# Placement of the quantiser's turns among the convolution products, and the point in the schedule where the attention-weighted side columns are copied

A Trainium2 kernel in raw Bass, reviewed for correctness before it was run.

## The reference

~~~python
import numpy as np
import jax
import jax.numpy as jnp
def _softmax(x, axis=-1):
    return jax.nn.softmax(x, axis=axis)
def _gelu(x):
    return jax.nn.gelu(x, approximate=True)
def _silu(x):
    return jax.nn.silu(x)
def _sigmoid(x):
    return jax.nn.sigmoid(x)
def _layernorm(x, axis=-1, eps=1e-05):
    m = jnp.mean(x, axis=axis, keepdims=True)
    v = jnp.var(x, axis=axis, keepdims=True)
    return (x - m) / jnp.sqrt(v + eps)
def _scatter_add(tgt, idx, src, axis=0):
    return tgt.at[idx].add(src)
def _segment_sum(src, seg, n):
    return jax.ops.segment_sum(src, seg, n)
kernel_name = 'mk_conv_preact_d2_conv_nhwc64_r2_232b6f'
def setup_inputs(seed: int=0):
    np.random.seed(seed)
    _w = jnp.asarray
    def _rec_inputs():
        import jax
        import jax.numpy as jnp
        _gk = jax.random.key(seed)
        x = -0.000125 + 0.9999 * jax.random.normal(jax.random.fold_in(_gk, 1), (8, 128, 128, 32), jnp.float32)
        return x
    x = _rec_inputs()
    def _L0_conv_setup():
        import jax, jax.numpy as jnp
        import numpy as np
        LEAK = 0.3
        BN_EPS = 0.001
        def _conv(x, w, b, dil=1):
            y = jax.lax.conv_general_dilated(x, w, window_strides=(1, 1), padding='SAME', rhs_dilation=(dil, dil), dimension_numbers=('NHWC', 'HWIO', 'NHWC'))
            return y + b
        def _lrelu(x):
            return jnp.where(x >= 0, x, LEAK * x)
        def _dwt_haar(x):
            a = x[:, ::2, ::2, :]
            b = x[:, ::2, 1::2, :]
            c = x[:, 1::2, ::2, :]
            d = x[:, 1::2, 1::2, :]
            LL = (a + b + c + d) * 0.5
            LH = (c + d - a - b) * 0.5
            HL = (b + d - a - c) * 0.5
            HH = (a - b - c + d) * 0.5
            return (LL, LH, HL, HH)
        def _idwt_haar(LL, LH, HL, HH):
            a = (LL - LH - HL + HH) * 0.5
            b = (LL - LH + HL - HH) * 0.5
            c = (LL + LH - HL - HH) * 0.5
            d = (LL + LH + HL + HH) * 0.5
            B, h, w, C = LL.shape
            top = jnp.stack([a, b], axis=3).reshape(B, h, 2 * w, C)
            bot = jnp.stack([c, d], axis=3).reshape(B, h, 2 * w, C)
            return jnp.stack([top, bot], axis=2).reshape(B, 2 * h, 2 * w, C)
        key = jax.random.key(seed)
        ks = jax.random.split(key, 32)
        B, H, W, C, F = (8, 128, 128, 32, 32)
        s = 0.05
        def nrm(k, shape, scale=s):
            return jax.random.normal(k, shape, jnp.float32) * scale
        inp = {'x': jax.random.normal(ks[0], (B, H, W, C), jnp.float32), 'w15': nrm(ks[1], (5, 5, 3 * C, F)), 'b15': nrm(ks[2], (F,)), 'w25': nrm(ks[3], (5, 5, F, F)), 'b25': nrm(ks[4], (F,)), 'w13': nrm(ks[5], (3, 3, 3 * C, F)), 'b13': nrm(ks[6], (F,)), 'w23': nrm(ks[7], (3, 3, F, F)), 'b23': nrm(ks[8], (F,)), 'w12': nrm(ks[9], (2, 2, 3 * C, F)), 'b12': nrm(ks[10], (F,)), 'w22': nrm(ks[11], (2, 2, F, F)), 'b22': nrm(ks[12], (F,)), 'wd1': nrm(ks[13], (3, 3, F, F)), 'bd1': nrm(ks[14], (F,)), 'wd2': nrm(ks[15], (3, 3, F, F)), 'bd2': nrm(ks[16], (F,)), 'wd3': nrm(ks[17], (3, 3, F, F)), 'bd3': nrm(ks[18], (F,)), 'wca': nrm(ks[19], (1, 1, F, 3 * C)), 'bca': nrm(ks[20], (3 * C,)), 'wcb': nrm(ks[21], (3, 3, 4 * C, F)), 'bcb': nrm(ks[22], (F,)), 'bn_gamma': jnp.ones((F,), jnp.float32) + nrm(ks[23], (F,)), 'bn_beta': nrm(ks[24], (F,)), 'bn_mean': nrm(ks[25], (F,)), 'bn_var': jnp.ones((F,), jnp.float32) + jax.random.uniform(ks[26], (F,), jnp.float32) * 0.1, 'whf': nrm(ks[27], (1, 1, 3 * C, C)), 'bhf': nrm(ks[28], (C,))}
        return inp
    _L0_conv_all = _L0_conv_setup()
    _L0_conv_in = {k: v for k, v in _L0_conv_all.items() if k in ('w15', 'b15', 'w25', 'b25', 'w13', 'b13', 'w23', 'b23', 'w12', 'b12', 'w22', 'b22', 'wd1', 'bd1', 'wd2', 'bd2', 'wd3', 'bd3', 'wca', 'bca', 'wcb', 'bcb', 'bn_gamma', 'bn_beta', 'bn_mean', 'bn_var', 'whf', 'bhf')}
    del _L0_conv_all
    def _L1_conv_setup():
        import jax, jax.numpy as jnp
        import numpy as np
        key = jax.random.key(seed)
        k1, k2 = jax.random.split(key)
        x = jax.random.normal(k1, (32, 32, 32, 32), dtype=jnp.float32)
        codebook = jax.random.normal(k2, (512, 32), dtype=jnp.float32) * 0.1
        return {'x': x, 'codebook': codebook}
    _L1_conv_all = _L1_conv_setup()
    _L1_conv_in = {k: v for k, v in _L1_conv_all.items() if k in ('codebook',)}
    del _L1_conv_all
    return {'x': x, 'L0_conv_w15': _L0_conv_in['w15'], 'L0_conv_b15': _L0_conv_in['b15'], 'L0_conv_w25': _L0_conv_in['w25'], 'L0_conv_b25': _L0_conv_in['b25'], 'L0_conv_w13': _L0_conv_in['w13'], 'L0_conv_b13': _L0_conv_in['b13'], 'L0_conv_w23': _L0_conv_in['w23'], 'L0_conv_b23': _L0_conv_in['b23'], 'L0_conv_w12': _L0_conv_in['w12'], 'L0_conv_b12': _L0_conv_in['b12'], 'L0_conv_w22': _L0_conv_in['w22'], 'L0_conv_b22': _L0_conv_in['b22'], 'L0_conv_wd1': _L0_conv_in['wd1'], 'L0_conv_bd1': _L0_conv_in['bd1'], 'L0_conv_wd2': _L0_conv_in['wd2'], 'L0_conv_bd2': _L0_conv_in['bd2'], 'L0_conv_wd3': _L0_conv_in['wd3'], 'L0_conv_bd3': _L0_conv_in['bd3'], 'L0_conv_wca': _L0_conv_in['wca'], 'L0_conv_bca': _L0_conv_in['bca'], 'L0_conv_wcb': _L0_conv_in['wcb'], 'L0_conv_bcb': _L0_conv_in['bcb'], 'L0_conv_bn_gamma': _L0_conv_in['bn_gamma'], 'L0_conv_bn_beta': _L0_conv_in['bn_beta'], 'L0_conv_bn_mean': _L0_conv_in['bn_mean'], 'L0_conv_bn_var': _L0_conv_in['bn_var'], 'L0_conv_whf': _L0_conv_in['whf'], 'L0_conv_bhf': _L0_conv_in['bhf'], 'L1_conv_codebook': _L1_conv_in['codebook']}
def reference(x, L0_conv_w15, L0_conv_b15, L0_conv_w25, L0_conv_b25, L0_conv_w13, L0_conv_b13, L0_conv_w23, L0_conv_b23, L0_conv_w12, L0_conv_b12, L0_conv_w22, L0_conv_b22, L0_conv_wd1, L0_conv_bd1, L0_conv_wd2, L0_conv_bd2, L0_conv_wd3, L0_conv_bd3, L0_conv_wca, L0_conv_bca, L0_conv_wcb, L0_conv_bcb, L0_conv_bn_gamma, L0_conv_bn_beta, L0_conv_bn_mean, L0_conv_bn_var, L0_conv_whf, L0_conv_bhf, L1_conv_codebook):
    import jax
    import jax.numpy as jnp
    def _L0_conv_ref(x, w15, b15, w25, b25, w13, b13, w23, b23, w12, b12, w22, b22, wd1, bd1, wd2, bd2, wd3, bd3, wca, bca, wcb, bcb, bn_gamma, bn_beta, bn_mean, bn_var, whf, bhf):
        import jax, jax.numpy as jnp
        import numpy as np
        LEAK = 0.3
        BN_EPS = 0.001
        def _conv(x, w, b, dil=1):
            y = jax.lax.conv_general_dilated(x, w, window_strides=(1, 1), padding='SAME', rhs_dilation=(dil, dil), dimension_numbers=('NHWC', 'HWIO', 'NHWC'))
            return y + b
        def _lrelu(x):
            return jnp.where(x >= 0, x, LEAK * x)
        def _dwt_haar(x):
            a = x[:, ::2, ::2, :]
            b = x[:, ::2, 1::2, :]
            c = x[:, 1::2, ::2, :]
            d = x[:, 1::2, 1::2, :]
            LL = (a + b + c + d) * 0.5
            LH = (c + d - a - b) * 0.5
            HL = (b + d - a - c) * 0.5
            HH = (a - b - c + d) * 0.5
            return (LL, LH, HL, HH)
        def _idwt_haar(LL, LH, HL, HH):
            a = (LL - LH - HL + HH) * 0.5
            b = (LL - LH + HL - HH) * 0.5
            c = (LL + LH - HL - HH) * 0.5
            d = (LL + LH + HL + HH) * 0.5
            B, h, w, C = LL.shape
            top = jnp.stack([a, b], axis=3).reshape(B, h, 2 * w, C)
            bot = jnp.stack([c, d], axis=3).reshape(B, h, 2 * w, C)
            return jnp.stack([top, bot], axis=2).reshape(B, 2 * h, 2 * w, C)
        LL, LH, HL, HH = _dwt_haar(x)
        hf = jnp.concatenate([LH, HL, HH], axis=-1)
        x1 = _lrelu(_conv(_lrelu(_conv(hf, w15, b15)), w25, b25))
        x2 = _lrelu(_conv(_lrelu(_conv(hf, w13, b13)), w23, b23))
        x3 = _lrelu(_conv(_lrelu(_conv(hf, w12, b12)), w22, b22))
        added = x1 + x2 + x3
        y = _lrelu(_conv(added, wd1, bd1, dil=2))
        y = _lrelu(_conv(y, wd2, bd2, dil=2))
        y = _lrelu(_conv(y, wd3, bd3, dil=2))
        alpha = jax.nn.sigmoid(_conv(y, wca, bca))
        phf = alpha * hf
        ll_exp = jnp.concatenate([LL, phf], axis=-1)
        z = _conv(ll_exp, wcb, bcb)
        z = (z - bn_mean) * jax.lax.rsqrt(bn_var + BN_EPS) * bn_gamma + bn_beta
        pLL = z * jax.nn.sigmoid(z)
        phf2 = _conv(phf, whf, bhf)
        return _idwt_haar(pLL, phf2, HL, HH)
    def _L1_conv_ref(x, codebook):
        import jax, jax.numpy as jnp
        import numpy as np
        b, h, w, d = x.shape
        xf = x.reshape(b * h * w, d)
        x_sq = jnp.sum(xf ** 2, axis=1, keepdims=True)
        c_sq = jnp.sum(codebook ** 2, axis=1)
        dot = xf @ codebook.T
        dists = x_sq - 2.0 * dot + c_sq
        idx = jnp.argmin(dists, axis=1)
        vq = codebook[idx]
        return vq.reshape(b, h, w, d)
    def _gn(v, G=32, eps=1e-05):
        B_, H_, W_, C_ = v.shape
        g = v.reshape(B_, H_, W_, G, C_ // G)
        m = jnp.mean(g, axis=(1, 2, 4), keepdims=True)
        s = jnp.var(g, axis=(1, 2, 4), keepdims=True)
        return ((g - m) / jnp.sqrt(s + eps)).reshape(v.shape)
    def _ln_c(v, eps=1e-06):
        m = jnp.mean(v, axis=-1, keepdims=True)
        s = jnp.var(v, axis=-1, keepdims=True)
        return (v - m) / jnp.sqrt(s + eps)
    def _ln_t(v, eps=1e-05):
        m = jnp.mean(v, axis=-1, keepdims=True)
        s = jnp.var(v, axis=-1, keepdims=True)
        return (v - m) / jnp.sqrt(s + eps)
    def _to_tokens(v):
        B_, H_, W_, C_ = v.shape
        return v.reshape(B_, H_ * W_, C_)
    def _from_tokens(t, like):
        return t.reshape(like.shape)
    x = x + _L0_conv_ref(_gn(x), L0_conv_w15, L0_conv_b15, L0_conv_w25, L0_conv_b25, L0_conv_w13, L0_conv_b13, L0_conv_w23, L0_conv_b23, L0_conv_w12, L0_conv_b12, L0_conv_w22, L0_conv_b22, L0_conv_wd1, L0_conv_bd1, L0_conv_wd2, L0_conv_bd2, L0_conv_wd3, L0_conv_bd3, L0_conv_wca, L0_conv_bca, L0_conv_wcb, L0_conv_bcb, L0_conv_bn_gamma, L0_conv_bn_beta, L0_conv_bn_mean, L0_conv_bn_var, L0_conv_whf, L0_conv_bhf)
    x = x + _L1_conv_ref(_gn(x), L1_conv_codebook)
    return x
_drawn_inputs = setup_inputs
def setup_inputs(seed=0):
    import zlib
    import numpy as np
    out = dict(_drawn_inputs(seed))
    spreads = {}
    factors = {'L0_conv_w15': 5.424,
     'L0_conv_b15': 8.0,
     'L0_conv_w25': 5.206,
     'L0_conv_b25': 33.268,
     'L0_conv_w13': 8.0,
     'L0_conv_b13': 8.0,
     'L0_conv_w23': 8.0,
     'L0_conv_b23': 34.042,
     'L0_conv_w12': 8.0,
     'L0_conv_b12': 8.0,
     'L0_conv_w22': 8.0,
     'L0_conv_b22': 38.919,
     'L0_conv_wd1': 4.736,
     'L0_conv_bd1': 64.0,
     'L0_conv_wd2': 3.904,
     'L0_conv_bd2': 200.0,
     'L0_conv_wd3': 3.922,
     'L0_conv_bd3': 200.0,
     'L0_conv_wca': 3.748,
     'L0_conv_bca': 200.0,
     'L0_conv_bcb': 6.033,
     'L0_conv_bn_gamma': 34.486,
     'L0_conv_bn_beta': 4.373,
     'L0_conv_bn_mean': 4.624,
     'L0_conv_bn_var': 200.0,
     'L0_conv_bhf': 3.228}
    for name, (base, spread) in spreads.items():
        noise = np.random.default_rng([zlib.crc32(name.encode()), seed]).standard_normal(out[name].shape)
        drawn = base * np.exp(spread * noise) if base else spread * noise
        out[name] = jnp.asarray(drawn.astype(out[name].dtype))
    for name, factor in factors.items():
        out[name] = (out[name] * factor).astype(out[name].dtype)
    return out
~~~

## The kernel before

This version passed the check below.

Parts that the change does not touch are left out, as marked.

~~~python
import numpy as np
import concourse.bass as bass
from concourse import mybir
from concourse.alu_op_type import AluOpType as ALU
from contextlib import ExitStack
ACT = mybir.ActivationFunctionType
F32 = mybir.dt.float32
F32R = mybir.dt.float32r
U32 = mybir.dt.uint32
P = 128
IMAGES, HEIGHT, WIDTH, CH = 8, 128, 128, 32
CODES = 512
ROWS = HEIGHT // 2
COLS = WIDTH // 2
BLK = 4
JN = COLS // BLK
PAD = 2
RP = ROWS + 2 * PAD
HALF = JN // 2
MAP = JN * ROWS
XCHUNKS = 8
CW = WIDTH // XCHUNKS * CH
SIDE_LL = 3
TILES = WIDTH
JTILES = TILES // JN
CTILES = TILES // XCHUNKS
XTURN = 10
LEAD, REAR = 9, 13
BANKS = 4
PARTS = 3
STACKED = 16 * PARTS * BLK
KST = PARTS * CH + 2
LEAK = 0.3
PRIMED = 1
GN_EPS, BN_EPS = 1e-5, 1e-3
LL, HL, LH, HH = range(4)
BANDS = (LH, HL, HH)
CONVS = {
# ... lines 39 to 42 left out
    "w23": (1, (-1, 0, 1), (-1, 0, 1)),
    "w22": (1, (0, 1), (0, 1)),
    "wd1": (1, (-2, 0, 2), (-2, 0, 2)),
    "wd2": (1, (-2, 0, 2), (-2, 0, 2)),
    "wd3": (1, (-2, 0, 2), (-2, 0, 2)),
    "wca": (3, (0,), (0,)),
    "wcb": (4, (-1, 0, 1), (-1, 0, 1)),
    "whf": (3, (0,), (0,)),
}
OWN, EDGE, LEFT, RIGHT = range(4)
KINDS = {"w15": (OWN, EDGE), "w13": (OWN, LEFT, RIGHT), "w25": (OWN, EDGE), "w12": (OWN, RIGHT),
         "w23": (OWN, EDGE), "w22": (OWN, EDGE), "wd1": (OWN, EDGE), "wd2": (OWN, EDGE), "wd3": (OWN, EDGE),
         "wca": (OWN,), "wcb": (OWN, LEFT, RIGHT), "whf": (OWN,)}
PACKED = {"w23": ((-1, False), (0, True)), "w22": ((0, True),)}
def row_offsets(name, kind):
# ... lines 58 to 60 left out
def maps_of(name, kind):
    return range(CONVS[name][0] if kind in (OWN, EDGE) else 1)
def weight_slots():
    slots, first = {}, {}
# ... lines 65 to 72 left out
SLOTS, FIRST = weight_slots()
NW = FIRST["end"]
ORDER = ["w15", "w13", "w25", "w12", "w23", "w22", "wd1", "wd2", "wd3"]
GROUP = {}
# ... lines 77 to 82 left out
for _n in ("whf", "wcb"):
    for _h in range(2):
        GROUP[_n, _h] = len(GROUP)
NG = len(GROUP)
RING = 4
assert NG % RING == 0
COL = {n: i for i, n in enumerate(["b15", "b13", "b12", "b25", "b23", "b22", "bd1", "bd2", "bd3", "bca0", "bca1",
                                   "bca2", "bcb", "bn_gamma", "bn_beta", "bn_mean", "bn_var", "bhf"])}
def bank_turns():
    turns = []
    for c in range(XCHUNKS):
        turns.append(("ychunk", c))
        for t in range(c * CTILES, (c + 1) * CTILES):
            if t % CTILES == XTURN:
                turns.append(("xchunk", c))
            if t == TILES - 4:
                turns.append(("mean1",))
            if t == TILES - 2:
                turns.append(("var1",))
            turns.append(("tile", t))
    return turns
TURNS = bank_turns()
BANK = {x: i % BANKS for i, x in enumerate(TURNS)}
RUN_ENDS = [x[1] for x, y in zip(TURNS, TURNS[1:] + [("end",)]) if x[0] == "tile" and y[0] not in ("tile", "ychunk")]
def make_plan():
    plan = []
    for n in ORDER:
        for kind in KINDS[n]:
            for half in range(2):
                for m in maps_of(n, kind):
                    for ky in range(len(row_offsets(n, kind))):
                        plan.append(("mm", n, half, m, kind, ky))
    for m in range(3):
        for half in range(2):
            plan.append(("mm", "wca", half, m, OWN, 0))
    for m in range(4):
        if m == 3:
            plan += [("mm", "whf", half, 2, OWN, 0) for half in range(2)]
        for half in range(2):
            for ky in range(3):
                plan.append(("mm", "wcb", half, m, OWN, ky))
        if m in (1, 2):
            plan += [("mm", "whf", half, m - 1, OWN, 0) for half in range(2)]
        plan.append(("cbmap", m))
    for half in range(2):
        for kind in (LEFT, RIGHT):
            for ky in range(3):
                plan.append(("mm", "wcb", half, 0, kind, ky))
    at = {LEAD: [("mean2",)], LEAD + 4: [("var2",)], LEAD + 8: [("bias2",)], LEAD + 10: [("side",)]}
    places = [i for i in range(LEAD + 12, len(plan) - REAR)
              if not (plan[i][1] in ("w22", "wd1", "wd2", "wd3") and plan[i][4] != OWN)]
    for k, x in enumerate(TURNS):
        at.setdefault(places[k * len(places) // len(TURNS)], []).append(x)
    out = []
    for i, x in enumerate(plan):
        out += at.get(i, [])
        out.append(x)
    return out
PLAN = make_plan()
MAKER = {"w25": "w15", "w23": "w13", "w22": "w12", "wd2": "wd1", "wd3": "wd2", "wca": "wd3"}
LEAKY = ORDER
HAS_EDGE = ["w15", "w13", "w12", "wd1", "wd2"]
def last_products():
    seen = {}
    for i, x in enumerate(PLAN):
        if x[0] == "mm":
            key = ("wca", x[3], x[2]) if x[1] == "wca" else (x[1], x[2])
            seen.setdefault(key, []).append(i)
    return {k: (v[0], v[-1]) for k, v in seen.items()}
SPAN = last_products()
MAP_DONE = [max(j for j in range(i) if PLAN[j][0] == "mm") for i, x in enumerate(PLAN) if x[0] == "cbmap"]
EDGES = ((slice(0, P // 2), slice(1, JN), slice(0, JN - 1)),
         (slice(P // 2, P), slice(0, JN - 1), slice(1, JN)))
SIDES = ((0, slice(P - CH, P), slice(0, JN - 1), slice(1, JN)),
         (1, slice(0, CH), slice(1, JN), slice(0, JN - 1)))
def wait(eng, sem, value):
    if not isinstance(value, int) or value > 0:
        eng.wait_ge(sem, value)
def wait_apart(eng, sem, value, passed):
    wait(eng, sem, value)
    eng.sem_inc(passed, 1)
def conv_vq_kernel(nc, x, weights, params, codes4, codebook, ident, group_mean, part_mask, out):
    ctx = ExitStack()
    with ctx:
        def sb(name, shape, dt=F32):
            return ctx.enter_context(nc.sbuf_tensor(name, shape, dt))
        def sem(name):
            return ctx.enter_context(nc.semaphore(name))
        w_sb = sb("w_sb", [P, NW, P])
        prm = sb("prm", [P, len(COL)])
        idn = sb("idn", [P, P])
        gmean = sb("gmean", [P, P])
        pmask = sb("pmask", [P, 4])
        cb4 = sb("cb4", [P, CODES])
        cbs = sb("cbs", [P, CODES])
        factors = sb("factors", [P, P])
        cst = sb("cst", [P, CODES], F32R)
        yh = sb("yh", [P, 2, 2, P], F32R)
        yl = sb("yl", [P, 2, 2, P], F32R)
        yst = sb("yst", [P, 2, BLK, 2, P], F32R)
        xnat = sb("xnat", [P, 2, CW])
        xord = sb("xord", [P, 2, CW])
        xt = sb("xt", [P, 2, 2, 2, 2, ROWS])
        sd = sb("sd", [P, 2, 2, 2, ROWS])
        chigh = xt[:, 0].rearrange("p w j e i -> p (w j e i)").bitcast(F32R)
        brest = sd[:, :].rearrange("p s j e i -> p (s j e i)")
        bands = [sb(f"bands{i}", [P, 2, JN, 2, ROWS]) for i in range(2)]
        hf = [[sb(f"hf{m}{k}", [P, JN, RP]) for k in range(2)] for m in range(3)]
        lln = sb("lln", [P, JN, RP])
        side = [sb(f"side{k}", [P, JN, RP]) for k in range(2)]
        ha = [sb(f"ha{k}", [P, JN, RP]) for k in range(2)]
        hb = [sb(f"hb{k}", [P, JN, RP]) for k in range(2)]
        br = [sb(f"br{m}", [P, JN, ROWS]) for m in range(3)]
        z = sb("z", [P, 2, HALF, ROWS])
        hsum = sb("hsum", [P, JN, ROWS])
        ync = sb("ync", [P, 2, CW])
        vqc = sb("vqc", [P, 2, CW])
# ... lines 200 to 222 left out
        ring = [ctx.enter_context(nc.psum_tensor(f"ring{i}", [P, HALF, ROWS], F32)) for i in range(RING)]
        score = [ctx.enter_context(nc.psum_tensor(f"score{i}", [P, CODES], F32)) for i in range(4)]
# ... lines 225 to 247 left out
        s_sum = sem("s_sum")
        s_phf = sem("s_phf")
        s_pside = sem("s_pside")
        s_cbmap = sem("s_cbmap")
        s_band = sem("s_band")
# ... lines 253 to 275 left out
        LEAKY_TILE = {"w15": ha, "w13": hb, "w12": ha, "wd1": ha, "wd2": hb, "wd3": ha}
# ... lines 277 to 279 left out
        def rounds(eng, body):
# ... lines 281 to 285 left out
            body(IMAGES, 0, False, True, False)
        def own(tile, half, rows=slice(PAD, PAD + ROWS)):
            return tile[:, half * HALF:(half + 1) * HALF, rows]
        def raw(par, slot):
            return bands[par][:, slot // 2, :, slot % 2, :]
        @block.sync
        def _(sp):
            def load(b, k):
                wait(sp, s_xord, XCHUNKS * b + k - 1)
                for e in range(2):
                    sp.dma_start(xnat[e * ROWS:(e + 1) * ROWS, k % 2, :],
                                 xv[b, e, :, k * CW:(k + 1) * CW] if isinstance(b, int) else
                                 xv[bass.ds(b, 1), e, :, k * CW:(k + 1) * CW].rearrange("b i n -> (b i) n")
                                 ).then_inc(s_x[k % 2], 16)
            def store(v, c):
                sp.wait_ge(s_add, PRIMED + XCHUNKS * v + c + 1)
                for e in range(2):
                    sp.dma_start(ov[v, e, :, c * CW:(c + 1) * CW] if isinstance(v, int) else
                                 ov[bass.ds(v, 1), e, :, c * CW:(c + 1) * CW].rearrange("b i n -> (b i) n"),
                                 vqc[e * ROWS:(e + 1) * ROWS, c % 2, :]).then_inc(s_store[c % 2], 16)
            for dst, src in ((idn, ident), (gmean, group_mean), (prm, params), (cb4, codes4), (pmask, part_mask)):
                sp.dma_start(dst[:, :], src[:, :]).then_inc(s_const, 16)
            for k in range(XCHUNKS):
                load(0, k)
            def stack(v, j):
# ... lines 311 to 313 left out
                for k, part in enumerate((yh, yl, yh)):
                    for g in range(BLK):
                        sp.dma_start(yst[k * CH:(k + 1) * CH, j % 2, g].bitcast(F32),
                                     part[g * CH:(g + 1) * CH, j % 2].bitcast(F32)).then_inc(s_yst[j % 2], 16)
            def body(b, par, conv, quant, nxt):
                early = 4 if quant else XCHUNKS
                if nxt:
# ... lines 321 to 335 left out
        def _(pe):
            def transpose4(dst, src, last):
                for n in range(4):
                    t = nc.tensor.transpose(dst[:, n * P:(n + 1) * P], src(n), idn[:, :])
                t.then_inc(last, 1)
            def bank_free(v, turn, quant, nxt):
# ... lines 342 to 359 left out
            def xchunk(b, k, bank):
                pe.wait_ge(s_xord, XCHUNKS * b + k + 1)
                transpose4(score[bank], lambda n: xord[:, k % 2, n * P:(n + 1) * P], s_xT)
            def combine(which, src, bank, ready, n, done):
                pe.wait_ge(ready, n + 1)
                nc.tensor.matmul(score[bank][:, 0:1], gmean[:, :], src, start=True, stop=True).then_inc(done, 1)
            def mean(which, n, bank):
                combine(which, mv[which][:, 0:1], bank, s_agg[which], n, s_mean[which])
# ... lines 368 to 385 left out
            def source(n, m, kind):
                if kind in (LEFT, RIGHT):
                    return side[kind - LEFT]
                if n == "wcb" and m == 0:
                    return lln
                if n == "wcb":
                    return hf[m - 1][0]
                if n in ("w15", "w13", "w12", "whf"):
                    return hf[m][kind]
                return {"w25": ha, "w23": hb, "w22": ha, "wd1": hb, "wd2": ha, "wd3": hb, "wca": ha}[n][kind]
            def inputs_ready(b, n, half, m, kind):
                if n == "w15" and half == 0:
# ... lines 398 to 400 left out
                elif n in MAKER and m == 0:
                    if kind == 0:
                        pe.wait_ge(s_leaky, len(LEAKY) * 2 * b + GROUP[MAKER[n], half] + 1)
                    elif half == 0:
                        pe.wait_ge(s_edge, len(HAS_EDGE) * b + HAS_EDGE.index(MAKER[n]) + 1)
                elif n == "wd1":
                    if kind == 0:
                        pe.wait_ge(s_sum, 2 * b + half + 1)
                    elif half == 0:
                        pe.wait_ge(s_yedge, b + 1)
                elif n == "wcb":
                    if kind != OWN:
                        if kind == LEFT and half == 0:
                            pe.wait_ge(s_pside, b + 1)
                    elif m == 0:
                        if half == 0:
                            pe.wait_ge(s_lln, b + 1)
                    else:
                        pe.wait_ge(s_phf, 6 * b + 2 * (m - 1) + half + 1)
                elif n == "whf" and m == 2:
                    pe.wait_ge(s_phf, 6 * b + 2 * m + half + 1)
            def product(i, b, n, half, m, kind, ky, seen):
                key = ("wca", m, half) if n == "wca" else (n, half)
                first, last = SPAN[key]
                g = GROUP[key]
                if i == first:
                    wait(pe, s_free, NG * b + g - (RING - 1))
                if (n, half, m, kind) not in seen:
                    seen.add((n, half, m, kind))
                    if isinstance(b, int) and b == 0 and ("w", n) not in seen:
                        seen.add(("w", n))
                        pe.wait_ge(s_w[n], 16)
                    inputs_ready(b, n, half, m, kind)
                di = row_offsets(n, kind)[ky]
                t = nc.tensor.matmul(ring[g % RING][:, :, :], w_sb[:, SLOTS[n, m, kind, ky], :],
                                     own(source(n, m, kind), half, slice(PAD + di, PAD + di + ROWS)),
                                     start=(i == first), stop=(i == last))
                if i == last:
                    t.then_inc(s_grp, 1)
                elif i in MAP_DONE:
                    t.then_inc(s_cbmap, 1)
            def body(b, par, conv, quant, nxt):
                seen, v = set(), b - 1
                for i, step in enumerate(PLAN):
                    what = step[0]
                    if what == "mm" and conv:
                        product(i, b, *step[1:], seen)
                    elif quant and what == "mean2":
                        wait(pe, s_veps[0], b + 1 if conv else b)
                        wait(pe, s_idx, TILES * v)
                        mean(1, v, 0)
# ... lines 452 to 471 left out
            pe.wait_ge(s_init, 1)
            for k in range(XCHUNKS):
                if k >= BANKS:
                    pe.wait_ge(s_xev, k - BANKS + 1)
                xchunk(0, k, k % BANKS)
            mean(0, 0, 0)
            var(0, 0, 1)
            rounds(pe, body)
        @block.scalar
        def _(act):
            for n in CONVS:
                hi = min([f for f in FIRST.values() if f > FIRST[n]])
                act.dma_start(w_sb[:, FIRST[n]:hi, :], weights[:, FIRST[n]:hi, :]).then_inc(s_w[n], 16)
            def col(name):
                return prm[:, COL[name]:COL[name] + 1]
            def edge_copy(tiles):
                for p, src, dst in EDGES:
                    t = nc.scalar.copy(tiles[1][p, dst, PAD:PAD + ROWS], tiles[0][p, src, PAD:PAD + ROWS])
                return t
            def packed_copy(tiles, both):
                near = (0, 3) if both else (0,)
                for group in near:
                    src, dst = EDGES[group // 2][1:]
                    for shift in range(2):
                        to = abs(group - shift)
                        t = nc.scalar.copy(tiles[1][to * CH:(to + 1) * CH, dst, PAD:PAD + ROWS],
                                           tiles[0][group * CH:(group + 1) * CH, src,
                                                    PAD + shift:PAD + shift + ROWS])
                return t
            def evacuate(b, key):
                g = GROUP[key]
                n, half = key[0], key[-1]
                bank = ring[g % RING]
                act.wait_ge(s_grp, NG * b + g + 1)
                if n in LEAKY:
                    wait(act, s_leaky, len(LEAKY) * 2 * b + g - 1)
                    nc.scalar.activation(z[:, g % 2], bank[:, :, :], ACT.Identity, bias=col("b" + n[1:]))\
                        .then_inc(s_free, 1)
                    if half == 1 and n in HAS_EDGE:
                        act.wait_ge(s_leaky, len(LEAKY) * 2 * b + g + 1)
                        fill = packed_copy(LEAKY_TILE[n], n == "w13") if n in ("w13", "w12") else \
                            edge_copy(LEAKY_TILE[n])
                        fill.then_inc(s_edge, 1)
                    if half == 1 and n == "w22":
                        act.wait_ge(s_sum, 2 * b + 2)
                        edge_copy(hb).then_inc(s_yedge, 1)
                elif n == "wca":
                    m = key[1]
                    nc.scalar.activation(br[m][:, half * HALF:(half + 1) * HALF, :], bank[:, :, :],
                                         ACT.Sigmoid, bias=col(f"bca{m}")).then_inc(s_free, 1)
                    if m == 2 and half == 1:
                        for k in range(3):
                            act.wait_ge(s_phf, 6 * b + 2 * k + 2)
                            for to, near, src, dst in SIDES:
                                t = nc.scalar.copy(side[to][k * CH:(k + 1) * CH, dst, PAD:PAD + ROWS],
                                                   hf[k][0][near, src, PAD:PAD + ROWS])
                        t.then_inc(s_pside, 1)
                elif n == "whf":
                    t = nc.scalar.activation(br[2][:, half * HALF:(half + 1) * HALF, :], bank[:, :, :],
                                             ACT.Identity, bias=bhfh[:, :], scale=0.5)
                    t.then_inc(s_free, 1)
                else:
                    nc.scalar.activation(br[0][:, half * HALF:(half + 1) * HALF, :], bank[:, :, :],
                                         ACT.Identity, bias=bnbh[:, :], scale=bnsh[:, :])
                    t = nc.scalar.activation(br[1][:, half * HALF:(half + 1) * HALF, :], bank[:, :, :],
                                             ACT.Sigmoid, bias=bnb[:, :], scale=bns[:, :])
                    t.then_inc(s_free, 1)
            def high(v, par, j):
                act.wait_ge(s_band, v + 1)
                if j >= 2:
                    act.wait_ge(s_yst[j % 2], STACKED * ((JN // 2) * v + j // 2))
                nc.scalar.copy(yh[:, j % 2], bands[par][:, :, j].rearrange("p w e i -> p w (e i)"))\
                    .then_inc(s_yh, 1)
            def xorder(b, k):
                act.wait_ge(s_x[k % 2], 32 * ((XCHUNKS // 2) * b + k // 2 + 1))
                wait(act, s_xT, XCHUNKS * b + k - 1)
                src = xnat[:, k % 2, :].rearrange("p (j g w c) -> p w j g c", g=4, w=2, c=CH)
                dst = xord[:, k % 2, :].rearrange("p (w j g c) -> p w j g c", w=2, g=4, c=CH)
                for w in range(2):
                    t = nc.scalar.copy(dst[:, w], src[:, w])
                t.then_inc(s_xord, 1)
            def xcopy(b, k, bank):
                if k + 2 < XCHUNKS:
                    xorder(b, k + 2)
                act.wait_ge(s_xT, XCHUNKS * b + k + 1)
                wait(act, s_dwt, XCHUNKS * b + k - 1)
                nc.scalar.copy(xt[:, k % 2].rearrange("p w j e i -> p (w j e i)"), score[bank][:, :])\
                    .then_inc(s_xev, 1)
            def ycopy(v, c):
                act.wait_ge(s_yT, XCHUNKS * v + c + 1)
                act.wait_ge(s_add, PRIMED + XCHUNKS * v + max(c - 1, 0))
                dst = ync[:, c % 2, :].rearrange("p (j g w c) -> p j w g c", g=4, w=2, c=CH)
                src = score[BANK["ychunk", c]][:, :].rearrange("p (j w g c) -> p j w g c", g=4, w=2, c=CH)
                for j in range(2):
                    t = nc.scalar.copy(dst[:, j], src[:, j])
                t.then_inc(s_yev, 1)
            def normal_ll(n, par):
                wait(act, s_cbmap, 4 * (n - 1) + 1)
                nc.scalar.activation(lln[:, :, PAD:PAD + ROWS], raw(par, LL), ACT.Identity, bias=shift1[:, :],
                                     scale=scale1[:, :]).then_inc(s_lln, 1)
            def normal_own(n, par, m):
                act.wait_ge(s_norm, n + 1)
                wait(act, s_cbmap, 4 * (n - 1) + m + 2)
                nc.scalar.activation(hf[m][0][:, :, PAD:PAD + ROWS], raw(par, BANDS[m]), ACT.Identity,
                                     bias=0.0, scale=scale1[:, :]).then_inc(s_hfw, 1)
            def normal_side(n, par):
                for to, near, src, dst in SIDES:
                    for q in range(4):
                        band = raw(par, LL if q == SIDE_LL else BANDS[q])
                        t = nc.scalar.activation(side[to][q * CH:(q + 1) * CH, dst, PAD:PAD + ROWS],
                                                 band[near, src], ACT.Identity,
                                                 bias=shift1[near, :] if q == SIDE_LL else 0.0,
                                                 scale=scale1[near, :])
                t.then_inc(s_side, 1)
            def normal_edge(n, par, m):
                for p, s, d in EDGES:
                    t = nc.scalar.activation(hf[m][1][p, d, PAD:PAD + ROWS], raw(par, BANDS[m])[p, s],
                                             ACT.Identity, bias=0.0, scale=scale1[p, :])
                t.then_inc(s_hfw, 1)
            def body(b, par, conv, quant, nxt):
                v = b - 1
                for i, step in enumerate(PLAN):
                    what = step[0]
                    if nxt and i == 0:
                        for k in range(2):
                            xorder(b + 1, k)
                    if quant and what == "mean2":
                        for j in range(2):
                            high(v, 1 - par, j)
                    elif quant and what == "tile":
                        if step[1] % JTILES == JTILES // 2 and step[1] // JTILES + 2 < JN:
                            high(v, 1 - par, step[1] // JTILES + 2)
                    elif quant and what == "ychunk":
                        ycopy(v, step[1])
                    elif nxt and what == "xchunk":
                        xcopy(b + 1, step[1], BANK[step])
                    elif nxt and what == "cbmap" and step[1] == 3:
                        for m in range(3):
                            normal_own(b + 1, 1 - par, m)
                        normal_ll(b + 1, 1 - par)
                    elif conv and what == "side":
                        normal_side(b, par)
                    elif conv and what == "mm":
                        for key, (_, last) in SPAN.items():
                            if last == i:
                                evacuate(b, key)
                if nxt:
                    for m in range(3):
                        normal_edge(b + 1, 1 - par, m)
            act.wait_ge(s_zero, 1)
            act.wait_ge(s_bn, 1)
            for k in range(2):
                xorder(0, k)
            for k in range(XCHUNKS):
                xcopy(0, k, k % BANKS)
            for m in range(3):
                normal_own(0, 0, m)
            normal_ll(0, 0)
            for m in range(3):
                normal_edge(0, 0, m)
            rounds(act, body)
        @block.vector
        def _(dve):
            def after(ins, sem, value):
                ins.then_inc(sem, 1)
                dve.wait_ge(sem, value)
            def statistics(which, n, sem, base, bank, variances):
                dve.wait_ge(s_mean[which], n + 1)
                after(nc.vector.tensor_copy(mall[which][:, :], score[bank][:, 0:1]), sem, base + 1)
                after(nc.vector.tensor_tensor(dev[which][:, :], mv[which][:, 0:1], mall[which][:, :],
                                              ALU.subtract), sem, base + 2)
                nc.vector.scalar_tensor_tensor(out=vsum[which][:, :], in0=dev[which][:, :],
                                               scalar=dev[which][:, :], in1=variances, op0=ALU.mult,
                                               op1=ALU.add).then_inc(s_dev[which], 1)
            def variance(which, n, bank):
                dve.wait_ge(s_var[which], n + 1)
                nc.vector.tensor_scalar_add(veps[which][:, :], score[bank][:, 0:1], GN_EPS).then_inc(s_veps[which], 1)
                dve.wait_ge(s_rstd[which], n + 1)
            NSTEP = 2 * XCHUNKS + 5
            def xchunk(n, par, k):
                base = NSTEP * n + 2 * k
                dve.wait_ge(s_xev, XCHUNKS * n + k + 1)
                slot = xt[:, k % 2]
                nc.vector.bn_stats(st1[:, k, :], slot.rearrange("p w j e i -> p (w j e i)"))
                wait(dve, s_dwt, XCHUNKS * n + k)
                nc.vector.tensor_tensor(sd[:, 0], slot[:, 0], slot[:, 1], ALU.add).then_inc(s_dn, 1)
                nc.vector.tensor_tensor(sd[:, 1], slot[:, 1], slot[:, 0], ALU.subtract).then_inc(s_dn, 1)
                dve.wait_ge(s_dn, base + 2)
                js = slice(2 * k, 2 * k + 2)
                pair = sd[:, :].rearrange("p s j e i -> p e j s i")
                nc.vector.tensor_tensor(bands[par][:, 0, js], pair[:, 0], pair[:, 1], ALU.add)
                nc.vector.tensor_tensor(bands[par][:, 1, js], pair[:, 1], pair[:, 0], ALU.subtract)\
                    .then_inc(s_dwt, 1)
# ... lines 665 to 680 left out
            def leaky(b, n, half):
                g = GROUP[n, half]
                js = slice(half * HALF, (half + 1) * HALF)
                dst = own(LEAKY_TILE[n][0], half) if n in LEAKY_TILE else br[("w25", "w23", "w22").index(n)][:, js, :]
                dve.wait_ge(s_free, NG * b + g + 1)
                nc.vector.scalar_tensor_tensor(out=dst, in0=z[:, g % 2], scalar=LEAK, in1=z[:, g % 2],
                                               op0=ALU.mult, op1=ALU.max).then_inc(s_leaky, 1)
            def branch_sum(b, half):
                js = slice(half * HALF, (half + 1) * HALF)
                dve.wait_ge(s_leaky, len(LEAKY) * 2 * b + GROUP["w22", half] + 1)
                after(nc.vector.tensor_tensor(br[0][:, js, :], br[0][:, js, :], br[1][:, js, :], ALU.add),
                      s_dc, 2 * b + half + 1)
                nc.vector.tensor_tensor(own(hb[0], half), br[0][:, js, :], br[2][:, js, :], ALU.add)\
                    .then_inc(s_sum, 1)
            ESTEP, LSTEP, QSTEP = 6, 4, 2 + 2 + 1 + 3
# ... lines 696 to 743 left out
            def var2(v):
                variance(1, v, 1)
                base = QSTEP * v + 4
                after(nc.vector.tensor_scalar_mul(scale2[:, :], rstd[1][:, :], 2.0), s_dq, base + 1)
                nc.vector.tensor_scalar(factors[0:CH, :], idn[0:CH, :], 0.0, mall[1][0:CH, :],
                                        ALU.mult, ALU.subtract).then_inc(s_neg, 1)
                nc.vector.tensor_scalar(cbs[0:3 * CH, :], cb4[0:3 * CH, :], scale2[0:3 * CH, :], None, ALU.mult)\
                    .then_inc(s_cbs, 1)
            def bias2(v):
                base = QSTEP * v + 5
                hh, lo, bb = slice(0, 2 * CH), slice(2 * CH, 3 * CH), slice(3 * CH, KST)
                dve.wait_ge(s_cbs, v + 1)
                nc.vector.tensor_copy(cst[hh, :], cbs[hh, :])
# ... lines 757 to 770 left out
            def index(v, t):
                wait_apart(dve, s_top, TILES * v + t + 1, s_passed[0])
                nc.vector.max_index(idx[:, t // CTILES % 2, t % CTILES, :], top8[:, t % 4, :],
                                    score[BANK["tile", t]][:, :]).then_inc(s_idx, 1)
            def body(b, par, conv, quant, nxt):
                v = b - 1
                pending = None
                if quant:
                    finish(v, 1 - par)
                for i, step in enumerate(PLAN):
# ... lines 781 to 787 left out
                    elif quant and what == "tile":
                        t = step[1]
                        maximum(v, t)
                        if pending is not None:
                            index(v, pending)
                        pending = t
# ... lines 794 to 802 left out
                    elif nxt and what == "var1":
                        var1(b + 1, 1 - par, BANK[step])
                    elif conv and what == "cbmap" and step[1] == 3:
                        upper_bands(b, par)
                    elif conv and what == "mm" and step[1] == "wcb" and SPAN["wcb", step[2]][1] == i:
                        lower_bands(b, par, step[2])
                    elif conv and what == "mm":
                        n, half = step[1], step[2]
                        if n in LEAKY and SPAN[n, half][1] == i:
                            leaky(b, n, half)
                            if n == "w22":
                                branch_sum(b, half)
            squares = slice(3 * CH, P)
            nc.vector.memset(factors[0:3 * CH, :], 0.0)
            nc.vector.memset(yst[3 * CH:KST].bitcast(F32).rearrange("p s g w n -> p (s g w n)"), 1.0)
            nc.vector.memset(factors[squares, :], -1.0).then_inc(s_init, 1)
            dve.wait_ge(s_const, 16 * 5)
# ... lines 820 to 838 left out
        def _(pool):
            def rsqrt(dst, src, done):
                nc.gpsimd.tensor_tensor(dst[:, :], src[:, :], power[:, :], ALU.pow).then_inc(done, 1)
            def norm(which, n):
                pool.wait_ge(s_veps[which], n + 1)
                rsqrt(rstd[which], veps[which], s_rstd[which])
            def gather(v, t):
# ... lines 846 to 850 left out
                nc.gpsimd.indirect_dma_start(
                    vqc[:, c % 2, w * CH:(w + 1) * CH], None, codebook[:, :],
                    bass.IndirectOffsetOnAxis(idx[:, c % 2, k, 0:1], 0)).then_inc(s_gather[c % 2], 16)
            def low(v, par, j):
# ... lines 855 to 862 left out
            def attend(b, m):
                for half in range(2):
                    js = slice(half * HALF, (half + 1) * HALF)
                    pool.wait_ge(s_free, NG * b + GROUP["wca", m, half] + 1)
                    nc.gpsimd.tensor_tensor(own(hf[m][0], half), own(hf[m][0], half), br[m][:, js, :], ALU.mult)\
                        .then_inc(s_phf, 1)
            def body(b, par, conv, quant, nxt):
                v = b - 1
                for i, step in enumerate(PLAN):
# ... lines 872 to 884 left out
                    elif nxt and what == "var1":
                        norm(0, b + 1)
                    elif conv and what == "mm":
                        for m in range(3):
                            if SPAN["wca", m, 1][1] == i:
# ... lines 890 to 894 left out
            nc.gpsimd.memset(power[:, :], -0.5)
            tiles = [t for pair in (*hf, (lln,), side, ha, hb) for t in pair]
            for t in tiles:
                last = nc.gpsimd.memset(t[:, :, :], 0.0)
# ... lines 899 to 905 left out
def block_matrices(w, name):
    rows, cols = CONVS[name][1:]
    n = FIRST[name]
    out = np.zeros((BLK, CH, len([k for k in SLOTS if k[0] == name]), BLK, CH), w.dtype)
    for (conv, m, kind, ky), slot in SLOTS.items():
        if conv != name:
            continue
        for g in range(BLK):
            row, src = rows[ky], m
            if kind == OWN:
                at = g
            elif kind == EDGE and name in PACKED:
                row, both = PACKED[name][ky]
                at = BLK if g < BLK // 2 else -1
                if g in (1, 2):
                    row += 1
                    if not both:
                        continue
            elif kind == EDGE:
                at = g + BLK if g < BLK // 2 else g - BLK
            else:
                at = -1 if kind == LEFT else BLK
                src = {"wcb": {SIDE_LL: 0, 0: 1, 1: 2, 2: 3}}.get(name, {0: 0, 1: 1, 2: 2}).get(g)
                if src is None:
                    continue
            for to in range(BLK):
                if at - to in cols:
                    tap = w[rows.index(row), cols.index(at - to)]
                    if name == "wca":
                        out[g, :, slot - n, to, :] = tap[:, src * CH:(src + 1) * CH]
                    else:
                        out[g, :, slot - n, to, :] = tap[src * CH:(src + 1) * CH, :]
    return out.reshape(P, -1, P)
def kernel(**inputs):
# ... lines 940 to 943 left out
    weights = np.concatenate([block_matrices(a[n], n) for n in CONVS], axis=1)
    bca = a["bca"].reshape(3, CH)
    a.update(bca0=bca[0], bca1=bca[1], bca2=bca[2])
    params = np.stack([np.tile(a[n], BLK) for n in COL], axis=1)
# ... lines 948 to 950 left out
    arrays = {
# ... lines 952 to 954 left out
        "codes4": np.ascontiguousarray(np.tile(code.T, (BLK, 1))),
        "codebook": code,
        "ident": np.eye(P, dtype=f32),
        "group_mean": np.tile(np.eye(CH, dtype=f32), (BLK, BLK)) / f32(BLK),
# ... lines 959 to 961 left out
    args = [nc.dram_tensor(f"in_{n}", arrays[n].shape, F32, kind="ExternalInput").ap() for n in names]
    out = nc.dram_tensor("out", (IMAGES, HEIGHT, WIDTH, CH), F32, kind="ExternalOutput").ap()
# ... lines 964 to 967 left out
~~~

## The change

The plan interleaves 146 score, transpose and statistics turns with the convolution products. The change lets turns also stand before the half-0 edge products of `w22`, `wd1`, `wd2` and `wd3`, so they spread over more places. On the scalar engine, the copies that refresh `side` from the attended `hf` tiles leave the `wca` evacuation for a later step, `("cbmap", 1)`. The scalar engine then does not stall on the Pool multiplications right after the last sigmoid, while `side` is still ready for the LEFT/RIGHT products of `wcb`.

~~~diff
--- before.py
+++ after.py
@@ -129,9 +129,9 @@
             for ky in range(3):
                 plan.append(("mm", "wcb", half, 0, kind, ky))
     at = {LEAD: [("mean2",)], LEAD + 4: [("var2",)], LEAD + 8: [("bias2",)], LEAD + 10: [("side",)]}
     places = [i for i in range(LEAD + 12, len(plan) - REAR)
-              if not (plan[i][1] in ("w22", "wd1", "wd2", "wd3") and plan[i][4] != OWN)]
+              if not (plan[i][1] in ("w22", "wd1", "wd2", "wd3") and plan[i][4] != OWN and plan[i][2] == 1)]
     for k, x in enumerate(TURNS):
         at.setdefault(places[k * len(places) // len(TURNS)], []).append(x)
     out = []
     for i, x in enumerate(plan):
@@ -518,15 +518,8 @@
                 elif n == "wca":
                     m = key[1]
                     nc.scalar.activation(br[m][:, half * HALF:(half + 1) * HALF, :], bank[:, :, :],
                                          ACT.Sigmoid, bias=col(f"bca{m}")).then_inc(s_free, 1)
-                    if m == 2 and half == 1:
-                        for k in range(3):
-                            act.wait_ge(s_phf, 6 * b + 2 * k + 2)
-                            for to, near, src, dst in SIDES:
-                                t = nc.scalar.copy(side[to][k * CH:(k + 1) * CH, dst, PAD:PAD + ROWS],
-                                                   hf[k][0][near, src, PAD:PAD + ROWS])
-                        t.then_inc(s_pside, 1)
                 elif n == "whf":
                     t = nc.scalar.activation(br[2][:, half * HALF:(half + 1) * HALF, :], bank[:, :, :],
                                              ACT.Identity, bias=bhfh[:, :], scale=0.5)
                     t.then_inc(s_free, 1)
@@ -541,8 +534,15 @@
                 if j >= 2:
                     act.wait_ge(s_yst[j % 2], STACKED * ((JN // 2) * v + j // 2))
                 nc.scalar.copy(yh[:, j % 2], bands[par][:, :, j].rearrange("p w e i -> p w (e i)"))\
                     .then_inc(s_yh, 1)
+            def weighted_sides(b):
+                for k in range(3):
+                    act.wait_ge(s_phf, 6 * b + 2 * k + 2)
+                    for to, near, src, dst in SIDES:
+                        t = nc.scalar.copy(side[to][k * CH:(k + 1) * CH, dst, PAD:PAD + ROWS],
+                                           hf[k][0][near, src, PAD:PAD + ROWS])
+                t.then_inc(s_pside, 1)
             def xorder(b, k):
                 act.wait_ge(s_x[k % 2], 32 * ((XCHUNKS // 2) * b + k // 2 + 1))
                 wait(act, s_xT, XCHUNKS * b + k - 1)
                 src = xnat[:, k % 2, :].rearrange("p (j g w c) -> p w j g c", g=4, w=2, c=CH)
@@ -610,8 +610,10 @@
                             normal_own(b + 1, 1 - par, m)
                         normal_ll(b + 1, 1 - par)
                     elif conv and what == "side":
                         normal_side(b, par)
+                    elif conv and what == "cbmap" and step[1] == 1:
+                        weighted_sides(b)
                     elif conv and what == "mm":
                         for key, (_, last) in SPAN.items():
                             if last == i:
                                 evacuate(b, key)
~~~

## The check

The check is the build for the chip, then a run in the instruction-level simulator with its race detector on. The run must end, and the outputs must be finite and agree with the reference within bounds. The ways it can end:

A. it passes
B. a data race: two accesses to the same memory (SBUF, PSUM or DRAM) that nothing orders, a PSUM bank conflict among them
C. a semaphore race: a wait that different increments can meet, or an increment or clear that is not ordered with a wait and can change what the wait sees
D. deadlock or hang: instructions wait on each other for ever, whether the build finds the cycle, the simulator stops, or the run times out
E. NaN or inf turns up in an output or on the way
F. wrong values: finite, but they differ from the reference by more than the check allows
G. a read of memory that was never written or still holds another tile's data, or an access out of bounds
H. the build refuses the kernel: no space, an operand or instruction that the hardware rules do not allow, or a check of the builder such as low-precision accumulation
I. the chip stops the program with an error

## The review, before the run

**Plan arithmetic.** The ORDER products number 60+30+20+16+10+6+36 = 178, so `wca` is at 178–183. The `wcb`/`whf` block starts at 184. `cbmap` 0, 1, 2 and 3 fall at 190, 199, 208 and 217. The LEFT/RIGHT products of `wcb` fill 218–229, so `len(plan)` is 230. `places` covers 21..216, less 20 entries before and less 10 after, so it grows from 176 to 186. With 146 turns there is still at most one turn per place. The filter indexes `plan[i][4]` and `plan[i][2]` only after the name test, so the two-element `cbmap` entries are safe.

**Turns against fixed steps.** All turns lie at 215 or below. `var1` is k=143, places[182] = 213, which is before `cbmap` 3. So `normal_own(b + 1, ...)` waiting on `s_norm` refers to an earlier step. `mean2`, `var2`, `bias2` and `side` stay at 9–19, ahead of every turn. The order within TURNS, hence `BANK` and `RUN_ENDS`, is unchanged.

**PSUM.** New turns now fall between products of an open accumulation. They write `score[...]`, while the products write `ring[...]`. Each tensor fills one 2 KiB bank. The Trainium skill's PSUM page says a starting matmul clears written-bits only in its own bank, so the open `ring` sums survive.

**Deadlock through placement.** The compute engines walk the same PLAN, and the visible waits among them point to earlier steps or to another engine's work at the same step. The lagged `index(v, pending)` depends on turn order, not on plan index. Turns remain dense. The remaining excluded gaps, the half-1 edge products, need nothing from Pool.

**`side`: writers and readers.**
- `normal_side` writes it at 19, and `w13` and `w12` read it.
- At 199 ACT has already passed `act.wait_ge(s_grp, NG * b + g + 1)` for `wca`, so those reads are finished.
- The next readers, `wcb` LEFT/RIGHT at 218 and later, wait `pe.wait_ge(s_pside, b + 1)`. One increment per image is kept.
- `normal_side(b + 1)` follows the `wcb` evacuations, which wait for the last products.

**`s_phf` at the new point.** Pool issues `attend(b, 2)` at plan 183 and needs only the `s_free` increments of the `wca` evacuations, which precede 199 on ACT. Six increments per image meet waits of 6b+2, 6b+4 and 6b+6. No cycle: PE needs `s_pside` only at 218.

**What the earlier wait used to cover.**
- Between 184 and 199 ACT now runs only turns without `s_phf`: `high(v, 15)` at k=122 and `ycopy(v, 7)` at k=126.
- They carry their own waits on `s_yst` and `s_add`, the same as earlier j and c, which ran before any `s_phf` wait in the old order.
- `br[2]` is rewritten by the `whf` evacuation at 209–210, and `br[0]`/`br[1]` at 223 and later. All follow the wait of 6b+6 at 199. The `whf` map-2 products also wait on `s_phf` themselves.

**`hf[k][0]` reuse.** `weighted_sides` reads it at 199, and `normal_own(b + 1)` overwrites it at 217 on the same queue. A semaphore path exists as well: `xcopy` of chunk 7 (k=137, plan 205) signals `s_xev`, which feeds the statistics, the `var1` turn and `s_norm`. Pool's next write waits for the next image's `wca` evacuation. PE's concurrent use is read-only.

**Dispatch.** The new `elif conv and what == "cbmap" and step[1] == 1` is not shadowed, because the earlier `cbmap` branch tests 3. It runs for all eight convolution rounds, including the last with `nxt` false, and not in the final quantise-only round.

**Numerics and shapes.** Product order, operands and copy slices are identical. No new buffer or dtype appears.

**Least trusted place.** Pool's and DVE's left-out turn handling, where a lagged gather could meet `attend`. The distance between consecutive turns there is at most two plan steps, so PE reaches the next turn before 191, its first `s_phf` wait.

Chances: A 0.89, B 0.04, C 0.01, D 0.04, E 0.003, F 0.01, G 0.003, H 0.003, I 0.001.

Forecast: A

## The result

The version passed the check.

## Which parts matter

Each of these was run through the same check:

- the change without its part at lines 133 to 133 (from `if not (plan[i][1] in ("w22", "wd1", "wd2", "wd3") and plan[i][4] != O`) of the kernel before: passed the check
- the change without its part at lines 522 to 528 (from `if m == 2 and half == 1:`) of the kernel before: failed with a data race ("RaceCondition: Single-core race (core 0) / WRITE(side0) without proper synchronization with prior op WRITE(side0) which is Activation instruction #116, but this WRITE is only synchronized with Activation instructions through #115. / Prior Instruction I-5407 : ACT TensorCopy wait:S[s_phf]>=2 out=[dt.float32@side0_set+70:[[1088, 32], [68, 15], [1, 64]]] in=[dt.float32@hf00_set+104450:[[1088, 32], [68, 15], [1, 64]]] ")

## Why

**The result.** The version passes. The riskiest places are the bytes that `weighted_sides` writes and reads, since the six copies moved from plan step 183 to step 199.

**Writes to `side`, and the run that decides.** With the old block at lines 522 to 528 left in, the same copies run twice per image on ACT, at 183 and again at 199. That run failed with a data race: a WRITE of `side0` against a prior WRITE of `side0`.
- The prior copy is printed with `wait:S[s_phf]>=2`. Since the wait is `6 * b + 2 * k + 2`, this is image 0 with k = 0.
- The later write is known to be ordered only through Activation #115, one short of the prior copy's #116. In the code, the instruction just before the first copy is the last `wca` sigmoid. Its `s_free` leads Pool to the last `s_phf` increment, so an ACT wait for 6 proves completion up to that sigmoid and no further. That #115 is this sigmoid is an inference that fits.
- In image 0 no ACT turn falls between 183 and 199. `high` and `ycopy` need `quant`, and the transpose chunks stand at 182 and 205.

So the detector does not accept ACT's queue alone as order between these two overlapping SBUF writes. Deleting the old block is a necessary part of the move. The doubled block would also raise `s_pside` twice per image against PE's wait for `b + 1`, so from image 1 that wait could be met early (not run).

**Why the remaining copies are ordered.**
- `normal_side` writes `side` at 19, and the `w13` and `w12` products read it. Before 199, ACT passes `act.wait_ge(s_grp, NG * b + g + 1)` for `wca`, which PE signals after those reads. Through PE the same wait can cover the earlier `normal_side` writes. PE's wait for them is not in the printed lines.
- The LEFT and RIGHT `wcb` products start at 218 behind `pe.wait_ge(s_pside, b + 1)`. One increment per image meets it.

**Reading `hf[k][0]` before it is overwritten.** `normal_own(b + 1, ...)` rewrites these tiles at 217. `s_pside` does not help here, since PE waits for it only at 218. The path is `xcopy` of chunk 7 at 205. It follows the copies on ACT, signals `s_xev`, and feeds the statistics that end in `act.wait_ge(s_norm, n + 1)`. Part of that chain is in left-out lines. At `cbmap` 2, step 208, the copies would stand after that `xcopy` and lose this path (not run). At `cbmap` 3 the earlier `elif nxt and what == "cbmap" and step[1] == 3` would shadow the new branch and starve `s_pside` (not run).

**No cycle.** ACT at 199 waits for six `s_phf` increments. `attend` as printed needs only the `s_free` increments of the `wca` evacuations for them, and those are issued at 178 to 183.

**The filter.** With the old filter and the moved copies the kernel also passed, so the wider `places` is not needed for correctness. Under the old filter chunk 7 falls at 206, still between 199 and 217. With the new one it falls at 205. `var1` is at 213 in both.

**Not settled.** The new filter together with the old copy position was not run. The left-out waits of the turns rest on the passing run alone, and no run shows the speed.

## On a chip

Only the last of the six copies carries `s_pside`, and the `hf` reuse leans on a later `xcopy` signalling for earlier copies, so both rest on ScalarE finishing its work in order. The Trainium skill's PSUM page calls that queue strict FIFO, but nothing shown measures this pattern on a chip. No timing is shown either.

## The review in hindsight

The review forecast A, and it was right. The deciding step was to list, for each buffer the moved copies touch, a semaphore path on both sides of step 199: the `wca` wait on `s_grp` for `side`, and chunk 7 at plan 205 through `s_xev` to `s_norm` for `hf[k][0]`. Counting the plan to 230 steps made that second path checkable. The review also asked what the earlier `s_phf` wait used to cover, which is the right question when a wait moves later.

One wording could mislead, though both of its statements hold. The review says `normal_own(b + 1)` overwrites `hf[k][0]` "on the same queue" and adds that "A semaphore path exists as well", as though the queue were a first answer. The run with the old block left in shows that two overlapping ACT writes with only the queue between them are reported as a race. That pair is write after write; a read followed by an overwrite with only the queue between them was not run. For `side` the review closed PE's reads but did not name the write-after-write between `normal_side` and `weighted_sides`. The `s_grp` wait it quoted can cover that too.

The place it trusted least, the left-out turn handling, did not fail. Its argument there, on the distance between turns, is not tested separately by any run.

## What to carry to other kernels

When a group of writes is moved to a later step, check that the old copy is gone. Two writes to the same SBUF bytes by ScalarE, with no semaphore path between them, were reported as a race here although both sit in one queue. For each buffer the moved code reads or writes, find the semaphore path to the accesses before and after the new place, and count the step at which that path is signalled. A wait that is already met proves nothing by itself about instructions issued after the one that led to its increment.
